# A change to a kernel

A Trainium2 kernel in raw Bass. Each change is traced through the code before it is run; then its result is given, and at the end why.

## The inputs

From the reference program:

~~~python
kernel_name = 'mk_adj_resnorm_d1_adj_r2_172529'
_drawn_inputs = setup_inputs
def setup_inputs(seed: int=0):
    np.random.seed(seed)
    _w = jnp.asarray
    def _rec_inputs():
        import jax
        import jax.numpy as jnp
        _gk = jax.random.key(seed)
        x = 7.22e-05 + 1 * jax.random.normal(jax.random.fold_in(_gk, 1), (128, 128, 512), jnp.float32)
        _w = (1.0 + jnp.arange(128, dtype=jnp.float32)) ** (-0.5)
        _w = _w / _w.mean()
        _pij = jnp.clip(0.125 * _w[:, None] * _w[None, :], 0.0, 1.0)
        _a = jax.random.uniform(jax.random.fold_in(_gk, 2), (128, 128)) < _pij
        _a = jnp.logical_or(_a, jnp.eye(128, dtype=bool))
        _af = _a.astype(jnp.float32)
        adj = _af
        return (x, adj)
    x, adj = _rec_inputs()
    def _L0_gnn_setup():
        import jax, jax.numpy as jnp
        import numpy as np
        EPS = 1e-08
        def _row_stochastic_causal(A, causal_mask):
            A = A * causal_mask
            deg = jnp.maximum(A.sum(axis=-1, keepdims=True), EPS)
            return A / deg
        key = jax.random.key(seed)
        k = jax.random.split(key, 5)
        B, N, D = (4, 1024, 512)
        s = 1.0 / np.sqrt(D)
        h = jax.random.normal(k[0], (B, N, D), dtype=jnp.float32)
        W_lang = jax.random.normal(k[1], (D, D), dtype=jnp.float32) * s
        W_grav = jax.random.normal(k[2], (D, D), dtype=jnp.float32) * s
        W_V = jax.random.normal(k[3], (D, D), dtype=jnp.float32) * s
        W_O = jax.random.normal(k[4], (D, D), dtype=jnp.float32) * s
        causal_mask = jnp.tril(jnp.ones((N, N), dtype=jnp.float32))
        gate_logit = jnp.zeros((), jnp.float32)
        log_sigma = jnp.zeros((), jnp.float32)
        return {'h': h, 'causal_mask': causal_mask, 'W_lang': W_lang, 'W_grav': W_grav, 'W_V': W_V, 'W_O': W_O, 'gate_logit': gate_logit, 'log_sigma': log_sigma}
    _L0_gnn_all = _L0_gnn_setup()
    _L0_gnn_in = {k: v for k, v in _L0_gnn_all.items() if k in ('W_lang', 'W_grav', 'W_V', 'W_O', 'gate_logit', 'log_sigma')}
    del _L0_gnn_all
    return {'x': x, 'adj': adj, 'L0_gnn_W_lang': _L0_gnn_in['W_lang'], 'L0_gnn_W_grav': _L0_gnn_in['W_grav'], 'L0_gnn_W_V': _L0_gnn_in['W_V'], 'L0_gnn_W_O': _L0_gnn_in['W_O'], 'L0_gnn_gate_logit': _L0_gnn_in['gate_logit'], 'L0_gnn_log_sigma': _L0_gnn_in['log_sigma']}
def setup_inputs(seed=0):
    import zlib
    import numpy as np
    out = dict(_drawn_inputs(seed))
    spreads = {}
    factors = {}
    for name, (base, spread) in spreads.items():
        noise = np.random.default_rng([zlib.crc32(name.encode()), seed]).standard_normal(out[name].shape)
        drawn = base * np.exp(spread * noise) if base else spread * noise
        out[name] = jnp.asarray(drawn.astype(out[name].dtype))
    for name, factor in factors.items():
        out[name] = (out[name] * factor).astype(out[name].dtype)
    return out
~~~

## The kernel

This version passes the check below. Parts that the changes do not touch are left out, as marked.

~~~python
from contextlib import ExitStack
import concourse.bass as bass
from concourse import mybir
import numpy as np
F32 = mybir.dt.float32
F32R = mybir.dt.float32r
I32 = mybir.dt.int32
ALU = mybir.AluOpType
ACT = mybir.ActivationFunctionType
AX_X = mybir.AxisListType.X
B, N, D = 128, 128, 512
P = 128
# ... lines 13 to 18 stand in the diff
LN_EPS = 1e-5
ROOT_MAGIC = float(0x5F3759DF)
NEWTON = 3
ROW_START = [sum(C - r for r in range(d)) for d in range(C)]
UBLOCKS = sum(C - d for d in range(C))
# ... lines 24 to 29 stand in the diff
        def sb(name, shape, dt=F32):
            return ctx.enter_context(nc.sbuf_tensor(name, shape, dt))
        def psum(name, shape):
            return ctx.enter_context(nc.psum_tensor(name, shape, F32))
        def sem(name):
            return ctx.enter_context(nc.semaphore(name))
# ... lines 36 to 38 left out
        wvo_lo = sb("wvo_lo", [P, C, D], F32R)
        x_nodes = [sb(f"x_nodes{i}", [P, GB, D]) for i in range(2)]
        xt_hi = [sb(f"xt_hi{i}", [P, C, GB, N], F32R) for i in range(2)]
        xt_lo = [sb(f"xt_lo{i}", [P, C, GB, N], F32R) for i in range(2)]
        t_hi = sb("t_hi", [P, C, GB, A, N], F32R)
# ... lines 44 to 50 stand in the diff
        s_l = sb("s_l", [P, GB, N])
        m_l = sb("m_l", [P, GB, N])
        d_g = sb("d_g", [P, GB, N])
        e_g = sb("e_g", [P, GB, N])
        edges = sb("edges", [P, A, GB, N])
        kt_whole = sb("kt_whole", [P, GB, N])
        kt_hi = sb("kt_hi", [P, GB, N], F32R)
        kt_lo = sb("kt_lo", [P, GB, N], F32R)
# ... lines 59 to 63 left out
        coef = sb("coef", [P, 3, A, GB])
        row_scale = sb("row_scale", [P, A, GB])
        stats = sb("stats", [P, GB, 6])
# ... lines 67 to 70 left out
        ln_root = sb("ln_root", [P, 4, GB])
        ln_bias = sb("ln_bias", [P, GB])
        ident = sb("ident", [P, P])
        off_diag = sb("off_diag", [P, P])
        adj_sb = sb("adj_sb", [P, N])
        mask = sb("mask", [P, N])
# ... lines 77 to 80 left out
        wl_raw, wg_raw, wv_raw, wo_raw = (sb(f"{n}_raw", [P, C, D]) for n in ("wl", "wg", "wv", "wo"))
        def in_raw(t, first, shape):
            n = int(np.prod(shape))
            names = "xyz"[:len(shape)]
            flat = t[:].rearrange("p c d -> p (c d)")[:, first:first + n]
            sizes = dict(zip(names, shape))
            return flat.rearrange(f"p ({' '.join(names)}) -> p {' '.join(names)}", **sizes)
# ... lines 88 to 93 stand in the diff
        def halves(t):
            flat = t[:].rearrange("p c b a n -> p (c b a n)")
            return tuple(flat[:, i * C * D:(i + 1) * C * D].rearrange("p (c d) -> p c d", c=C) for i in range(2))
# ... lines 97 to 100 left out
        ring = [psum(f"ring{i}", [P, D]) for i in range(RING)]
        xt_ps = psum("xt_ps", [P, C, N])
        gram_ps = psum("gram_ps", [P, GB, A, N])
        turn_ps = psum("turn_ps", [P, GB, N])
# ... lines 105 to 113 left out
        ones_made, mask_made = sem("ones_made"), sem("mask_made")
        mask_turned, mask_t_made = sem("mask_turned"), sem("mask_t_made")
        gate_exp, sigma_exp, scalar_step = sem("gate_exp"), sem("sigma_exp"), sem("scalar_step")
        w_hi_made, w_lo_made = sem("w_hi_made"), sem("w_lo_made")
        g_made, u_hi_made, u_lo_made = sem("g_made"), sem("u_hi_made"), sem("u_lo_made")
        wot_made, wot_hi_made, wot_lo_made = sem("wot_made"), sem("wot_hi_made"), sem("wot_lo_made")
        wvo_made, wvo_hi_made, wvo_lo_made = sem("wvo_made"), sem("wvo_hi_made"), sem("wvo_lo_made")
        x_loaded = [[sem(f"x_loaded{i}_{b}") for b in range(GB)] for i in range(2)]
        y_stored = [sem(f"y_stored{b}") for b in range(GB)]
        xt_made, t_made, v_made, o_made = sem("xt_made"), sem("t_made"), sem("v_made"), sem("o_made")
        gram_made, turned = sem("gram_made"), sem("turned")
# ... lines 125 to 131 stand in the diff
        edges_l_made, edges_g_made, degree_made = sem("edges_l_made"), sem("edges_g_made"), sem("degree_made")
# ... lines 133 to 138 stand in the diff
        ln_seed, ln_step = sem("ln_seed"), sem("ln_step")
        ln_ready, normed = sem("ln_ready"), sem("normed")
        def by_rows(w):
            return w.rearrange("(c p) d -> p c d", p=P)
        def x_loads(g, parity):
# ... lines 144 to 147 left out
        def _(sp):
            for k in range(C):
                sp.dma_start(wl_raw[:, k], w_lang[k * P:(k + 1) * P]).then_inc(wl_loaded[k], 16)
            sp.dma_start(wg_raw[:], by_rows(w_grav)).then_inc(wg_loaded, 16)
            for b in range(GB):
                sp.dma_start(x_nodes[0][:, b], x[b]).then_inc(x_loaded[0][b], 16)
            sp.dma_start(wo_raw[:], by_rows(w_o)).then_inc(wo_loaded, 16)
            sp.dma_start(wv_raw[:], by_rows(w_v)).then_inc(wv_loaded, 16)
            sp.dma_start(adj_sb[:], adj).then_inc(adj_loaded, 16)
            sp.dma_start(scalars[:, 0:1], gate_logit.partition_broadcast(P)).then_inc(gate_loaded, 16)
            sp.dma_start(scalars[:, 1:2], log_sigma.partition_broadcast(P)).then_inc(sigma_loaded, 16)
            for b in range(GB):
# ... lines 160 to 169 stand in the diff
                             allow_slow_non_contiguous=True).then_inc(scale_stored, 16)
                sp.wait_ge(scale_stored, 16 * (g + 1))
                sp.dma_start(scale_rows.rearrange("p b n -> p (b n)"),
                             scale_dram.rearrange("b n -> (b n)").partition_broadcast(P)).then_inc(scale_loaded, 16)
            def coef_to_rows(g):
                sp.wait_ge(coef_made, g + 1)
                sp.dma_start(coef_dram.rearrange("v n -> n v"), coef[:, 2].rearrange("p a b -> p (a b)"),
                             allow_slow_non_contiguous=True).then_inc(coef_stored, 16)
                sp.wait_ge(coef_stored, 16 * (g + 1))
# ... lines 179 to 202 stand in the diff
        def _(pe):
            def product(out, pairs):
                for n, (lhsT, rhs) in enumerate(pairs):
                    last = nc.tensor.matmul(out, lhsT, rhs, start=(n == 0), stop=(n == len(pairs) - 1))
                return last
            def turn_x(g, parity, b):
                pe.wait_ge(x_loaded[parity][b], x_loads(g, parity))
                for c in range(C):
                    last = nc.tensor.transpose(xt_ps[:, c], x_nodes[parity][:, b, c * P:(c + 1) * P], ident[:])
                last.then_inc(xt_made, 1)
            def project(g, parity, t):
                e, a = PROJECT_ORDER[t]
                pairs = []
# ... lines 216 to 221 left out
                product(ring[t % RING][:], pairs).then_inc(t_made, 1)
            def value(g, parity, b):
                pairs = []
                for c in range(C):
                    xh, xl = xt_hi[parity][:, c, b], xt_lo[parity][:, c, b]
                    pairs += [(xh, wvo_hi[:, c]), (xh, wvo_lo[:, c]), (xl, wvo_hi[:, c])]
# ... lines 228 to 242 stand in the diff
                last.then_inc(turned, 1)
            def projects(g, parity, after_setup=False):
                pe.wait_ge(xt_hi_made, GB * (g + 1))
                pe.wait_ge(xt_lo_made, GB * (g + 1))
                for t in range(NT):
                    if t >= RING:
                        pe.wait_ge(t_lo_made, NT * g + t - RING + 1)
                    elif after_setup:
                        pe.wait_ge(wot_lo_made, t + 1)
                    else:
                        pe.wait_ge(v_lo_made, GB * (g - 1) + t + 1)
# ... lines 254 to 257 left out
            for k in range(C):
                pe.wait_ge(w_lo_made, k + 1)
                for d in range(C):
                    own = slice(d * P, (d + 1) * P)
                    for n, (lhs, rhs) in enumerate(((wl_hi, wl_hi), (wl_hi, wl_lo), (wl_lo, wl_hi))):
                        last = nc.tensor.matmul(g_ps[0][d], lhs[:, k, own], rhs[:, k, G_FROM[d]:],
# ... lines 264 to 266 left out
            def gram_of_grav(d):
                own = slice(d * P, (d + 1) * P)
                pairs = []
# ... lines 270 to 273 left out
            def turn_wo(k):
                pe.wait_ge(u_lo_made, k + 1)
                for e in range(C):
                    last = nc.tensor.transpose(ring[k][:, e * P:(e + 1) * P], wo_raw[:, e, k * P:(k + 1) * P], ident[:])
# ... lines 278 to 294 left out
            for d in range(C):
                own = slice(d * P, (d + 1) * P)
                pairs = []
                for k in range(C):
                    pairs += [(lhs[:, k, own], rhs[:, k]) for lhs, rhs in ((wv_hi, wot_hi), (wv_hi, wot_lo), (wv_lo, wot_hi))]
                pe.wait_ge(t_lo_made, NT - RING + d + 1)
# ... lines 301 to 316 stand in the diff
                        if b == 0:
                            pe.wait_ge(wvo_lo_made, C)
                    else:
# ... lines 320 to 346 stand in the diff
                iteration(i + 1, 0)
            iteration(NG - 1, 1, last=True)
        @block.scalar
        def _(act):
            def hi_of(out, in_):
                return nc.scalar.activation(out, in_, ACT.Copy)
            def split_x(g, parity, b):
                act.wait_ge(xt_made, GB * g + b + 1)
                hi_of(xt_hi[parity][:, :, b], xt_ps[:]).then_inc(xt_hi_made, 1)
            def split_t(g, t):
                e, a = PROJECT_ORDER[t]
                act.wait_ge(t_made, NT * g + t + 1)
                hi_of(t_hi[:, e, :, a], ring[t % RING][:].rearrange("p (b n) -> p b n", b=GB)).then_inc(t_hi_made, 1)
            def split_v(g, b):
                act.wait_ge(v_made, GB * g + b + 1)
                hi_of(v_hi[:, b], ring[b][:]).then_inc(v_hi_made, 1)
# ... lines 363 to 399 left out
            for d in range(C):
                act.wait_ge(wvo_made, d + 1)
                hi_of(wvo_hi[:, d], ring[d][:]).then_inc(wvo_hi_made, 1)
            def copy_pl(g):
                act.wait_ge(gram_made, GB * (g + 1))
                act.wait_ge(diag_masked, 2 * (g + 1))
                nc.scalar.activation(p_l[:], gram_ps[:, :, 0], ACT.Copy).then_inc(pl_copied, 1)
# ... lines 407 to 436 stand in the diff
                iteration(i, 1)
# ... lines 438 to 444 stand in the diff
                return nc.vector.tensor_tensor(out, whole, hi.bitcast(F32), ALU.subtract)
            def split_x(g, parity, b):
                dve.wait_ge(xt_hi_made, GB * g + b + 1)
                lo_of(xt_lo[parity][:, :, b], xt_ps[:], xt_hi[parity][:, :, b]).then_inc(xt_lo_made, 1)
            def split_t(g, t):
                e, a = PROJECT_ORDER[t]
                dve.wait_ge(t_hi_made, NT * g + t + 1)
                lo_of(t_lo[:, e, :, a], ring[t % RING][:].rearrange("p (b n) -> p b n", b=GB), t_hi[:, e, :, a])\
                    .then_inc(t_lo_made, 1)
            def split_v(g, b):
                dve.wait_ge(v_hi_made, GB * g + b + 1)
                lo_of(v_lo[:, b], ring[b][:], v_hi[:, b]).then_inc(v_lo_made, 1)
            def over_nodes(v):
                return v.unsqueeze(2).broadcast_to([P, GB, N])
# ... lines 459 to 500 left out
            nc.vector.tensor_scalar(mix[:, 1], mix[:, 0], -1.0, 1.0, ALU.mult, ALU.add).then_inc(scalar_step, 1)
            dve.wait_ge(adj_loaded, 16)
            dve.wait_ge(ident_made, 1)
            nc.vector.tensor_scalar(off_diag[:], ident[:], -1.0, 1.0, ALU.mult, ALU.add).then_inc(off_made, 1)
            dve.wait_ge(off_made, 1)
            nc.vector.tensor_tensor(mask[:], adj_sb[:], off_diag[:], ALU.mult).then_inc(mask_made, 1)
            for t in range(NT):
                split_t(0, t)
            for d in range(C):
                dve.wait_ge(wvo_hi_made, d + 1)
# ... lines 511 to 524 stand in the diff
                dve.wait_ge(diag_made, g + 1)
                nc.vector.tensor_scalar(square[:], diag[:, :, 0], 2.0, EPS * EPS, ALU.mult, ALU.max)\
                    .then_inc(square_made, 1)
                dve.wait_ge(square_made, g + 1)
                nc.vector.tensor_scalar(square_half[:], square[:], -0.5, None, ALU.mult)
                nc.vector.tensor_scalar(root[:, 0].bitcast(I32), square[:].bitcast(I32), -0.5, ROOT_MAGIC,
                                        ALU.mult, ALU.add).then_inc(root_seed, 1)
            def make_q(g):
                dve.wait_ge(pl_copied, g + 1)
                nc.vector.tensor_tensor(q_g[:], gram_ps[:, :, 1], over_nodes(diag[:, :, 1]), ALU.subtract)\
                    .then_inc(q_made, 1)
            def add_s(g):
                dve.wait_ge(turned, 2 * g + 1)
                nc.vector.tensor_tensor(s_l[:], turn_ps[:], p_l[:], ALU.add).then_inc(s_made, 1)
            def add_d(g):
                dve.wait_ge(turned, 2 * g + 2)
                nc.vector.tensor_tensor(d_g[:], turn_ps[:], q_g[:], ALU.add).then_inc(d_made, 1)
            def edges_g(g):
                dve.wait_ge(e_made, g + 1)
                nc.vector.scalar_tensor_tensor(out=edges[:, 1], in0=e_g[:], scalar=1.0,
                                               in1=mask[:].unsqueeze(1).broadcast_to([P, GB, N]),
                                               op0=ALU.min, op1=ALU.mult).then_inc(edges_g_made, 1)
            def mask_l(g):
                dve.wait_ge(s_made, g + 1)
# ... lines 549 to 554 stand in the diff
                                               in1=mask_t[:].unsqueeze(1).broadcast_to([P, GB, N]),
                                               op0=ALU.max, op1=ALU.mult).then_inc(edges_t_made, 1)
            def edges_gt(g):
                nc.vector.scalar_tensor_tensor(out=edges_t[:, 1], in0=e_g[:], scalar=1.0,
                                               in1=mask_t[:].unsqueeze(1).broadcast_to([P, GB, N]),
                                               op0=ALU.min, op1=ALU.mult).then_inc(edges_t_made, 1)
            def coefficients(g):
                step = 4 * g
                dve.wait_ge(edges_g_made, g + 1)
                dve.wait_ge(edges_l_made, g + 1)
                nc.vector.tensor_reduce(degree[:], edges[:], AX_X, ALU.add).then_inc(degree_made, 1)
                dve.wait_ge(degree_made, g + 1)
                nc.vector.tensor_tensor(coef[:, 0], degree[:], row_scale[:], ALU.mult).then_inc(coef_step, 1)
                dve.wait_ge(coef_step, step + 1)
                nc.vector.tensor_scalar(coef[:, 1], coef[:, 0], EPS, None, ALU.max).then_inc(coef_step, 1)
                dve.wait_ge(coef_step, step + 2)
                nc.vector.reciprocal(coef[:, 0], coef[:, 1]).then_inc(coef_step, 1)
                dve.wait_ge(coef_step, step + 3)
                nc.vector.tensor_tensor(coef[:, 1], coef[:, 0], row_scale[:], ALU.mult).then_inc(coef_step, 1)
                dve.wait_ge(coef_step, step + 4)
                nc.vector.tensor_tensor(coef[:, 2], coef[:, 1], mix[:], ALU.mult).then_inc(coef_made, 1)
# ... lines 576 to 596 stand in the diff
                nc.vector.tensor_tensor(ln_part[:, 1], stats[:, :, 1], stats[:, :, 4], ALU.subtract)\
                    .then_inc(ln_part_made, 1)
                nc.vector.tensor_tensor(ln_part[:, 2], stats[:, :, 2], stats[:, :, 5], ALU.add).then_inc(ln_part_made, 1)
                dve.wait_ge(ln_part_made, step + 3)
                nc.vector.tensor_tensor(ln_part[:, 3], ln_part[:, 1], ln_part[:, 1], ALU.mult).then_inc(ln_part_made, 1)
# ... lines 602 to 605 left out
                nc.vector.scalar_tensor_tensor(out=ln_var[:], in0=ln_part[:, 3], scalar=0.25, in1=ln_part[:, 4],
                                               op0=ALU.mult, op1=ALU.add).then_inc(var_made, 1)
                dve.wait_ge(var_made, g + 1)
# ... lines 609 to 648 stand in the diff
            iteration(0, 0, first=True)
# ... lines 650 to 656 stand in the diff
            pool.wait_ge(ident_zeroed, 1)
            nc.gpsimd.affine_select(out=ident[:], in_=ident[:], compare_op=ALU.not_equal, fill=1.0, base=0,
                                    pattern=[[-1, P]], channel_multiplier=1).then_inc(ident_made, 1)
            def inverse_root(value_half, guess, out, step, base):
                for n in range(NEWTON):
# ... lines 662 to 664 left out
                    nc.gpsimd.tensor_tensor(guess[:, 1], guess[:, 0], guess[:, 0], ALU.mult).then_inc(step, 1)
                    pool.wait_ge(step, at + 1)
                    nc.gpsimd.tensor_tensor(guess[:, 2], guess[:, 1], value_half, ALU.mult).then_inc(step, 1)
                    pool.wait_ge(step, at + 2)
                    nc.gpsimd.tensor_tensor(guess[:, 1], guess[:, 2], three_halves[:], ALU.add).then_inc(step, 1)
                    pool.wait_ge(step, at + 3)
# ... lines 671 to 678 stand in the diff
                pool.wait_ge(root_seed, g + 1)
                inverse_root(square_half[:], root, row_scale[:, 0], root_step, NS * g)
            def edges_l(g):
                pool.wait_ge(mask_l_made, g + 1)
                pool.wait_ge(scale_loaded, 16 * (g + 1))
                nc.gpsimd.tensor_tensor(edges[:, 0], m_l[:], scale_rows[:], ALU.mult).then_inc(edges_l_made, 1)
            def scale_s(g):
                pool.wait_ge(s_made, g + 1)
                nc.gpsimd.tensor_tensor(s_scaled, s_l[:], row_scale[:, 0].unsqueeze(2).broadcast_to([P, GB, N]),
                                        ALU.mult).then_inc(s_scaled_made, 1)
            def scale_edges(g):
# ... lines 690 to 709 stand in the diff
    import numpy as _np
    import concourse.bacc as _bacc
# ... lines 712 to 724 left out
~~~

## The check

Each version is built for the chip and then run in the instruction-level simulator with its race detector on. The run must end, and the outputs must be finite and agree with the reference within bounds. A version can fail by a data race, a semaphore race, a deadlock, NaN or inf, wrong values, a read of memory that it has not written, or a refusal by the build. The simulator fills memory that was never written with NaN and refuses most reads of bytes that still belong to an earlier tile.

## Change 1, to the kernel above

~~~diff
--- before.py
+++ after.py
@@ -13,6 +13,7 @@
 C = D // P
 GB = 4
 NG = B // GB
+LAST = NG - 1
 A = 2
 RING = 4
 EPS = 1e-8
@@ -24,6 +25,7 @@
 G_FROM = [min(d * P, D - 256) for d in range(C)]
 PROJECT_ORDER = [(e, a) for a in range(A) for e in (3, 0, 2, 1)]
 NT = len(PROJECT_ORDER)
+GRAM_ORDER = [e for e, a in PROJECT_ORDER[:C]]
 assert (GB + NT + GB) % RING == 0 and GB == RING
 def attention_layernorm(nc, x, adj, w_lang, w_grav, w_v, w_o, gate_logit, log_sigma, y):
     with ExitStack() as ctx:
@@ -44,7 +46,6 @@
         t_lo = sb("t_lo", [P, C, GB, A, N], F32R)
         v_hi = sb("v_hi", [P, GB, D], F32R)
         v_lo = sb("v_lo", [P, GB, D], F32R)
-        y_nodes = sb("y_nodes", [P, GB, D])
         p_diag = sb("p_diag", [P, GB, A, N])
         p_l = sb("p_l", [P, GB, N])
         q_g = sb("q_g", [P, GB, N])
@@ -88,6 +89,7 @@
         s_scaled = in_raw(wg_raw, 0, [GB, N])
         scale_rows = in_raw(wg_raw, GB * N, [GB, N])
         edges_t = in_raw(wl_raw, 0, [A, GB, N])
+        y_nodes = [sb("y_nodes", [P, GB, D])[:], wo_raw[:]]
         coef_rows = in_raw(wl_raw, A * GB * N, [A, GB, N])
         scale_dram = nc.dram_tensor("scale_dram", (GB, N), F32).ap()
         coef_dram = nc.dram_tensor("coef_dram", (A * GB, N), F32).ap()
@@ -125,7 +127,7 @@
         xt_hi_made, xt_lo_made = sem("xt_hi_made"), sem("xt_lo_made")
         t_hi_made, t_lo_made = sem("t_hi_made"), sem("t_lo_made")
         v_hi_made, v_lo_made = sem("v_hi_made"), sem("v_lo_made")
-        resid_made = sem("resid_made")
+        x_copied, resid_made = sem("x_copied"), sem("resid_made")
         pl_copied, diag_masked, diag_made, q_made = sem("pl_copied"), sem("diag_masked"), sem("diag_made"), sem("q_made")
         square_made, root_seed, root_step, root_made = sem("square_made"), sem("root_seed"), sem("root_step"), sem("root_made")
         s_made, mask_l_made, d_made, e_made = sem("s_made"), sem("mask_l_made"), sem("d_made"), sem("e_made")
@@ -133,6 +135,7 @@
         scale_stored, scale_loaded = sem("scale_stored"), sem("scale_loaded")
         coef_step, coef_made = sem("coef_step"), sem("coef_made")
         coef_stored, coef_loaded = sem("coef_stored"), sem("coef_loaded")
+        scaled_l_made = sem("scaled_l_made")
         s_scaled_made, edges_t_made = sem("s_scaled_made"), sem("edges_t_made")
         scaled_made, kt_made, kt_hi_made, kt_lo_made = sem("scaled_made"), sem("kt_made"), sem("kt_hi_made"), sem("kt_lo_made")
         stats_made, ln_part_made, var_made = sem("stats_made"), sem("ln_part_made"), sem("var_made")
@@ -160,10 +163,10 @@
                 sp.dma_start(x_nodes[1][:, b], x[GB + b]).then_inc(x_loaded[1][b], 16)
             x_pairs = x.rearrange("(i q b) n d -> i q b n d", q=2, b=GB)
             y_pairs = y.rearrange("(i q b) n d -> i q b n d", q=2, b=GB)
-            def store(g, to, graphs):
-                for b in graphs:
+            def store(g, parity, to):
+                for b in range(GB):
                     sp.wait_ge(normed, GB * g + b + 1)
-                    sp.dma_start(to[b], y_nodes[:, b]).then_inc(y_stored[b], 16)
+                    sp.dma_start(to[b], y_nodes[parity][:, b]).then_inc(y_stored[b], 16)
             def scale_to_rows(g):
                 sp.wait_ge(root_step, NS * (g + 1))
                 sp.dma_start(scale_dram.rearrange("b n -> n b"), row_scale[:, 0],
@@ -179,24 +182,23 @@
                 sp.dma_start(coef_rows.rearrange("p a b n -> p (a b n)"),
                              coef_dram.rearrange("v n -> (v n)").partition_broadcast(P)).then_inc(coef_loaded, 16)
             def transfers(g, parity, y_before=None, x_after=None):
-                if y_before is not None:
-                    store(g - 1, y_before, range(0, 2))
-                scale_to_rows(g)
-                if y_before is not None:
-                    store(g - 1, y_before, range(2, GB))
-                coef_to_rows(g)
                 if x_after is not None:
                     for b in range(GB):
-                        sp.wait_ge(resid_made, GB * g + b + 1)
+                        sp.wait_ge(x_copied, GB * g + b + 1)
                         sp.dma_start(x_nodes[parity][:, b], x_after[b]).then_inc(x_loaded[parity][b], 16)
+                if g is not LAST:
+                    scale_to_rows(g)
+                    coef_to_rows(g)
+                if y_before is not None:
+                    store(g - 1, 1 - parity, y_before)
             transfers(0, 0, x_after=x_pairs[1, 0])
             with sp.Fori(0, NG // 2 - 2) as pair:
                 transfers(2 * pair + 1, 1, y_before=y_pairs[pair, 0], x_after=x_pairs[pair + 1, 1])
                 transfers(2 * pair + 2, 0, y_before=y_pairs[pair, 1], x_after=x_pairs[pair + 2, 0])
             transfers(NG - 3, 1, y_before=y_pairs[NG // 2 - 2, 0], x_after=x_pairs[NG // 2 - 1, 1])
             transfers(NG - 2, 0, y_before=y_pairs[NG // 2 - 2, 1])
-            transfers(NG - 1, 1, y_before=y_pairs[NG // 2 - 1, 0])
-            store(NG - 1, y_pairs[NG // 2 - 1, 1], range(GB))
+            transfers(LAST, 1, y_before=y_pairs[NG // 2 - 1, 0])
+            store(LAST, 1, y_pairs[NG // 2 - 1, 1])
             for b in range(GB):
                 sp.wait_ge(y_stored[b], 16 * NG)
         @block.tensor
@@ -228,15 +230,22 @@
                 product(ring[b][:], pairs).then_inc(v_made, 1)
             def gram(g, parity, b):
                 pairs = []
-                for c in range(C):
+                for c in GRAM_ORDER:
                     xh, xl = xt_hi[parity][:, c, b], xt_lo[parity][:, c, b]
                     th = t_hi[:, c, b].rearrange("p a n -> p (a n)")
                     tl = t_lo[:, c, b].rearrange("p a n -> p (a n)")
                     pairs += [(xh, th), (xh, tl), (xl, th)]
-                product(gram_ps[:, b].rearrange("p a n -> p (a n)"), pairs).then_inc(gram_made, 1)
+                out = gram_ps[:, b].rearrange("p a n -> p (a n)")
+                for n, (lhsT, rhs) in enumerate(pairs):
+                    if b == 0 and n in (0, len(pairs) - 3):
+                        pe.wait_ge(t_hi_made, NT * (g + 1) - (n == 0))
+                        pe.wait_ge(t_lo_made, NT * (g + 1) - (n == 0))
+                    last = nc.tensor.matmul(out, lhsT, rhs, start=(n == 0), stop=(n == len(pairs) - 1))
+                last.then_inc(gram_made, 1)
             def aggregate(g, b):
                 product(ring[b][:], [(kt_hi[:, b], v_hi[:, b]), (kt_hi[:, b], v_lo[:, b]),
                                      (kt_lo[:, b], v_hi[:, b])]).then_inc(o_made, 1)
+            k_last = kt_whole
             def turn(m):
                 for b in range(GB):
                     last = nc.tensor.transpose(turn_ps[:, b], m[:, b], ident[:])
@@ -301,16 +310,31 @@
                 product(ring[d][:], pairs).then_inc(wvo_made, 1)
             pe.wait_ge(mask_made, 1)
             nc.tensor.transpose(turn_ps[:, 0], mask[:], ident[:]).then_inc(mask_turned, 1)
+            def aggregates(g):
+                pe.wait_ge(kt_hi_made, g + 1)
+                pe.wait_ge(kt_lo_made, g + 1)
+                for b in range(GB):
+                    aggregate(g, b)
             def iteration(g, parity, first=False, last=False):
-                pe.wait_ge(t_hi_made, NT * (g + 1))
-                pe.wait_ge(t_lo_made, NT * (g + 1))
+                if not last:
+                    pe.wait_ge(xt_lo_made, GB * (g + 1))
+                    turn_x(g + 1, 1 - parity, 0)
                 if not first:
                     pe.wait_ge(pl_copied, g)
                     pe.wait_ge(q_made, g)
                 for b in range(GB):
                     gram(g, parity, b)
+                if not first:
+                    pe.wait_ge(v_lo_made, GB * g)
+                    aggregates(g - 1)
+                pe.wait_ge(pl_copied, g + 1)
+                if first:
+                    pe.wait_ge(mask_t_made, 1)
+                else:
+                    pe.wait_ge(d_made, g)
+                turn(p_l)
                 for b in range(GB):
-                    if not last:
+                    if not last and b:
                         pe.wait_ge(xt_lo_made, GB * (g + 1) + b)
                         turn_x(g + 1, 1 - parity, b)
                     if first:
@@ -320,27 +344,22 @@
                         pe.wait_ge(resid_made, GB * (g - 1) + b + 1)
                     value(g, parity, b)
                     if b == 0:
-                        pe.wait_ge(pl_copied, g + 1)
-                        if first:
-                            pe.wait_ge(mask_t_made, 1)
-                        else:
-                            pe.wait_ge(d_made, g)
-                        turn(p_l)
-                    if b == 1:
                         pe.wait_ge(q_made, g + 1)
                         pe.wait_ge(s_made, g + 1)
                         turn(q_g)
-                if not last:
+                    if b == 1 and last:
+                        pe.wait_ge(s_scaled_made, g + 1)
+                        pe.wait_ge(d_made, g + 1)
+                        turn(s_scaled)
+                if last:
+                    pe.wait_ge(kt_made, g + 1)
+                    pe.wait_ge(edges_l_made, g + 1)
+                    turn(k_last)
+                    pe.wait_ge(v_lo_made, GB * (g + 1))
+                    aggregates(g)
+                else:
                     for _ in projects(g + 1, 1 - parity):
                         pass
-                pe.wait_ge(kt_hi_made, g + 1)
-                pe.wait_ge(kt_lo_made, g + 1)
-                for b in range(GB):
-                    if last:
-                        pe.wait_ge(v_lo_made, GB * g + b + 1)
-                    else:
-                        pe.wait_ge(t_lo_made, NT * (g + 1) + NT - RING + b + 1)
-                    aggregate(g, b)
             iteration(0, 0, first=True)
             with pe.Fori(1, NG - 1, 2) as i:
                 iteration(i, 1)
@@ -407,30 +426,39 @@
             def exp_g(g):
                 act.wait_ge(d_made, g + 1)
                 nc.scalar.activation(e_g[:], d_g[:], ACT.Exp, scale=scalars[:, 6:7]).then_inc(e_made, 1)
-            def split_k(g):
-                act.wait_ge(kt_made, g + 1)
-                hi_of(kt_hi[:], kt_whole[:]).then_inc(kt_hi_made, 1)
-            def normalise(g, b):
+            def split_k(g, last):
+                if last:
+                    act.wait_ge(turned, 2 * g + 4)
+                else:
+                    act.wait_ge(kt_made, g + 1)
+                hi_of(kt_hi[:], turn_ps[:] if last else kt_whole[:]).then_inc(kt_hi_made, 1)
+            def normalise(g, parity, b):
                 act.wait_ge(ln_ready, g + 1)
-                nc.scalar.activation(y_nodes[:, b], y_nodes[:, b], ACT.Identity, scale=ln_root[:, 3, b:b + 1],
+                nc.scalar.activation(y_nodes[parity][:, b], y_nodes[parity][:, b], ACT.Identity, scale=ln_root[:, 3, b:b + 1],
                                      bias=ln_bias[:, b:b + 1]).then_inc(normed, 1)
             def iteration(g, parity, first=False, last=False):
+                if not last:
+                    split_x(g + 1, 1 - parity, 0)
                 copy_pl(g)
                 for b in range(GB):
-                    if not last:
+                    if not last and b:
                         split_x(g + 1, 1 - parity, b)
-                    if b == 2:
+                    if b == 1 and last:
+                        exp_g(g)
+                    if b == 2 and not last:
                         exp_g(g)
                     split_v(g, b)
-                    if not first:
-                        normalise(g - 1, b)
                 if last:
-                    split_k(g)
+                    split_k(g, last)
+                    for b in range(GB):
+                        normalise(g - 1, 1 - parity, b)
                 else:
                     for t in range(NT):
                         split_t(g + 1, t)
+                        if 1 <= t <= GB and not first:
+                            normalise(g - 1, 1 - parity, t - 1)
                         if t == 5:
-                            split_k(g)
+                            split_k(g, last)
             act.wait_ge(scalar_step, 4)
             iteration(0, 0, first=True)
             with act.Fori(1, NG - 1, 2) as i:
@@ -438,7 +466,7 @@
                 iteration(i + 1, 0)
             iteration(NG - 1, 1, last=True)
             for b in range(GB):
-                normalise(NG - 1, b)
+                normalise(LAST, 1, b)
         @block.vector
         def _(dve):
             def lo_of(out, whole, hi):
@@ -511,14 +539,13 @@
                 lo_of(wvo_lo[:, d], ring[d][:], wvo_hi[:, d]).then_inc(wvo_lo_made, 1)
             dve.wait_ge(mask_turned, 1)
             nc.vector.tensor_copy(mask_t[:], turn_ps[:, 0]).then_inc(mask_t_made, 1)
-            def mask_diagonal(g):
-                for half in range(2):
-                    graphs = slice(2 * half, 2 * half + 2)
-                    dve.wait_ge(gram_made, GB * g + 2 * half + 2)
-                    nc.vector.tensor_tensor(p_diag[:, graphs].rearrange("p b a n -> p (b a) n"),
-                                            gram_ps[:, graphs].rearrange("p b a n -> p (b a) n"),
-                                            ident[:].unsqueeze(1).broadcast_to([P, 2 * A, N]), ALU.mult)\
-                        .then_inc(diag_masked, 1)
+            def mask_diagonal(g, half):
+                graphs = slice(2 * half, 2 * half + 2)
+                dve.wait_ge(gram_made, GB * g + 2 * half + 2)
+                nc.vector.tensor_tensor(p_diag[:, graphs].rearrange("p b a n -> p (b a) n"),
+                                        gram_ps[:, graphs].rearrange("p b a n -> p (b a) n"),
+                                        ident[:].unsqueeze(1).broadcast_to([P, 2 * A, N]), ALU.mult)\
+                    .then_inc(diag_masked, 1)
             def diagonal(g):
                 dve.wait_ge(diag_masked, 2 * (g + 1))
                 nc.vector.tensor_reduce(diag[:], p_diag[:], AX_X, ALU.add).then_inc(diag_made, 1)
@@ -549,6 +576,11 @@
                 nc.vector.scalar_tensor_tensor(out=m_l[:], in0=s_l[:], scalar=0.0,
                                                in1=mask[:].unsqueeze(1).broadcast_to([P, GB, N]),
                                                op0=ALU.max, op1=ALU.mult).then_inc(mask_l_made, 1)
+            def edges_l_last(g):
+                dve.wait_ge(turned, 2 * g + 3)
+                nc.vector.scalar_tensor_tensor(out=edges[:, 0], in0=turn_ps[:], scalar=0.0,
+                                               in1=mask[:].unsqueeze(1).broadcast_to([P, GB, N]),
+                                               op0=ALU.max, op1=ALU.mult).then_inc(edges_l_made, 1)
             def edges_lt(g):
                 dve.wait_ge(s_scaled_made, g + 1)
                 nc.vector.scalar_tensor_tensor(out=edges_t[:, 0], in0=s_scaled, scalar=0.0,
@@ -576,21 +608,25 @@
             def sum_k(g):
                 dve.wait_ge(scaled_made, g + 1)
                 nc.vector.tensor_tensor(kt_whole[:], edges_t[:, 0], edges_t[:, 1], ALU.add).then_inc(kt_made, 1)
-            def split_k(g):
+            def sum_k_last(g):
+                dve.wait_ge(coef_made, g + 1)
+                nc.vector.tensor_tensor(edges[:, 0], edges[:, 0], over_nodes(coef[:, 2, 0]), ALU.mult)\
+                    .then_inc(scaled_l_made, 1)
+                dve.wait_ge(scaled_l_made, 1)
+                dve.wait_ge(scaled_made, g + 1)
+                nc.vector.tensor_tensor(kt_whole[:], edges[:, 0], edges[:, 1], ALU.add).then_inc(kt_made, 1)
+            def split_k(g, last=False):
                 dve.wait_ge(kt_hi_made, g + 1)
-                lo_of(kt_lo[:], kt_whole[:], kt_hi[:]).then_inc(kt_lo_made, 1)
-            def residual(g, parity, first):
-                for b in range(GB):
-                    dve.wait_ge(o_made, GB * g + b + 1)
-                    if not first:
-                        dve.wait_ge(y_stored[b], 16 * g)
-                    nc.vector.tensor_tensor(y_nodes[:, b], ring[b][:], x_nodes[parity][:, b], ALU.add)\
-                        .then_inc(resid_made, 1)
-                    if b:
-                        dve.wait_ge(resid_made, GB * g + b)
-                        nc.vector.bn_stats(stats[:, b - 1], y_nodes[:, b - 1]).then_inc(stats_made, 1)
-                dve.wait_ge(resid_made, GB * (g + 1))
-                nc.vector.bn_stats(stats[:, GB - 1], y_nodes[:, GB - 1]).then_inc(stats_made, 1)
+                lo_of(kt_lo[:], turn_ps[:] if last else kt_whole[:], kt_hi[:]).then_inc(kt_lo_made, 1)
+            def residual(g, parity, b):
+                dve.wait_ge(o_made, GB * g + b + 1)
+                dve.wait_ge(x_copied, GB * g + b + 1)
+                nc.vector.tensor_tensor(y_nodes[parity][:, b], ring[b][:], y_nodes[parity][:, b], ALU.add)\
+                    .then_inc(resid_made, 1)
+            def bn(g, parity, b):
+                dve.wait_ge(resid_made, GB * g + b + 1)
+                nc.vector.bn_stats(stats[:, b], y_nodes[parity][:, b]).then_inc(stats_made, 1)
+            def layernorm_start(g):
                 dve.wait_ge(stats_made, GB * (g + 1))
                 step = 5 * g
                 nc.vector.tensor_tensor(ln_part[:, 0], stats[:, :, 1], stats[:, :, 4], ALU.add).then_inc(ln_part_made, 1)
@@ -609,40 +645,78 @@
                 nc.vector.tensor_scalar(ln_var_half[:], ln_var[:], -0.5, None, ALU.mult)
                 nc.vector.tensor_scalar(ln_root[:, 0].bitcast(I32), ln_var[:].bitcast(I32), -0.5, ROOT_MAGIC,
                                         ALU.mult, ALU.add).then_inc(ln_seed, 1)
-            def iteration(g, parity, first=False, last=False):
-                mask_diagonal(g)
+            def iteration(g, parity, first=False):
+                before = None if first else (g - 1, 1 - parity)
+                split_x(g + 1, 1 - parity, 0)
+                mask_diagonal(g, 0)
+                mask_diagonal(g, 1)
+                if before:
+                    residual(*before, 0)
+                diagonal(g)
+                if before:
+                    residual(*before, 1)
+                make_q(g)
+                add_s(g)
+                if before:
+                    residual(*before, 2)
+                split_v(g, 0)
+                add_d(g)
+                split_x(g + 1, 1 - parity, 1)
+                if before:
+                    residual(*before, 3)
+                mask_l(g)
+                split_v(g, 1)
+                edges_lt(g)
+                split_x(g + 1, 1 - parity, 2)
+                if before:
+                    bn(*before, 0)
+                    bn(*before, 1)
+                edges_g(g)
+                split_v(g, 2)
+                split_x(g + 1, 1 - parity, 3)
+                coefficients(g)
+                split_v(g, 3)
+                if before:
+                    bn(*before, 2)
+                    bn(*before, 3)
+                    layernorm_start(*before[:1])
+                for t in range(NT):
+                    split_t(g + 1, t)
+                    if t == 1:
+                        edges_gt(g)
+                    if t == 5:
+                        sum_k(g)
+                split_k(g)
+            def last_iteration(g, parity):
+                before = (g - 1, 1 - parity)
+                mask_diagonal(g, 0)
+                mask_diagonal(g, 1)
+                diagonal(g)
+                residual(*before, 0)
+                residual(*before, 1)
+                make_q(g)
+                add_s(g)
+                residual(*before, 2)
+                split_v(g, 0)
+                add_d(g)
+                residual(*before, 3)
+                bn(*before, 0)
+                split_v(g, 1)
+                edges_g(g)
+                edges_l_last(g)
+                coefficients(g)
+                sum_k_last(g)
+                split_v(g, 2)
+                split_v(g, 3)
+                for b in range(1, GB):
+                    bn(*before, b)
+                split_k(g, last=True)
+                layernorm_start(*before[:1])
                 for b in range(GB):
-                    if not last:
-                        split_x(g + 1, 1 - parity, b)
-                    if b == 0:
-                        diagonal(g)
-                        make_q(g)
-                        add_s(g)
-                    if b == 3:
-                        edges_g(g)
-                        if last:
-                            coefficients(g)
-                    split_v(g, b)
-                    if b == 1:
-                        add_d(g)
-                        mask_l(g)
-                    if b == 2:
-                        edges_lt(g)
-                if last:
-                    edges_gt(g)
-                    sum_k(g)
-                    split_k(g)
-                else:
-                    coefficients(g)
-                    for t in range(NT):
-                        split_t(g + 1, t)
-                        if t == 1:
-                            edges_gt(g)
-                        if t == 5:
-                            sum_k(g)
-                        if t == 6:
-                            split_k(g)
-                residual(g, parity, first)
+                    residual(g, parity, b)
+                    bn(g, parity, b)
+                dve.wait_ge(ln_ready, g)
+                layernorm_start(g)
             dve.wait_ge(scalar_step, 6)
             dve.wait_ge(mask_made, 1)
             dve.wait_ge(mask_t_made, 1)
@@ -650,7 +724,7 @@
             with dve.Fori(1, NG - 1, 2) as i:
                 iteration(i, 1)
                 iteration(i + 1, 0)
-            iteration(NG - 1, 1, last=True)
+            last_iteration(LAST, 1)
         @block.gpsimd
         def _(pool):
             nc.gpsimd.memset(ident[:], 0.0).then_inc(ident_zeroed, 1)
@@ -671,8 +745,17 @@
                     nc.gpsimd.tensor_tensor(out if n == NEWTON - 1 else guess[:, 0], guess[:, 0], guess[:, 1],
                                             ALU.mult).then_inc(step, 1)
                 pool.wait_ge(step, base + NS)
-            def layernorm_factors(g):
+            def copy_x(g, parity, to_stored=True):
+                for b in range(GB):
+                    pool.wait_ge(xt_made, GB * g + b + 1)
+                    if to_stored:
+                        pool.wait_ge(y_stored[b], 16 * (g - 1))
+                    nc.gpsimd.tensor_tensor(y_nodes[parity][:, b], x_nodes[parity][:, b],
+                                            row_scale[:, 1, 0:1].broadcast_to([P, D]), ALU.mult).then_inc(x_copied, 1)
+            def layernorm_factors(g, first=False):
                 pool.wait_ge(ln_seed, g + 1)
+                if not first:
+                    pool.wait_ge(normed, GB * g)
                 inverse_root(ln_var_half[:], ln_root, ln_root[:, 3], ln_step, NS * g)
                 nc.gpsimd.tensor_tensor(ln_bias[:], ln_mean[:], ln_root[:, 3], ALU.mult).then_inc(ln_ready, 1)
             def node_scale(g):
@@ -690,20 +773,32 @@
                 pool.wait_ge(edges_t_made, 2 * (g + 1))
                 pool.wait_ge(coef_loaded, 16 * (g + 1))
                 nc.gpsimd.tensor_tensor(edges_t, edges_t, coef_rows, ALU.mult).then_inc(scaled_made, 1)
+            def scale_last(g):
+                pool.wait_ge(coef_made, g + 1)
+                nc.gpsimd.tensor_tensor(edges[:, 1], edges[:, 1], coef[:, 2, 1].unsqueeze(2).broadcast_to([P, GB, N]),
+                                        ALU.mult).then_inc(scaled_made, 1)
             pool.wait_ge(ones_made, 2)
-            def iteration(g, first=False):
-                if not first:
-                    layernorm_factors(g - 1)
+            def iteration(g, parity, before=2, last=False):
+                copy_x(g, parity, to_stored=before == 2)
                 node_scale(g)
                 scale_s(g)
-                edges_l(g)
-                scale_edges(g)
-            iteration(0, first=True)
-            with pool.Fori(1, NG - 1, 2) as i:
-                iteration(i)
-                iteration(i + 1)
-            iteration(NG - 1)
-            layernorm_factors(NG - 1)
+                if last:
+                    scale_last(g)
+                    layernorm_factors(g - 1)
+                else:
+                    edges_l(g)
+                    if before:
+                        layernorm_factors(g - 1, first=before == 1)
+                    scale_edges(g)
+            pool.wait_ge(wot_made, C)
+            iteration(0, 0, before=0)
+            iteration(1, 1, before=1)
+            with pool.Fori(2, LAST - 1, 2) as i:
+                iteration(i, 0)
+                iteration(i + 1, 1)
+            iteration(LAST - 1, 0)
+            iteration(LAST, 1, last=True)
+            layernorm_factors(LAST)
 _INS = ["x", "adj", "L0_gnn_W_lang", "L0_gnn_W_grav", "L0_gnn_W_V", "L0_gnn_W_O", "L0_gnn_gate_logit",
         "L0_gnn_log_sigma"]
 def kernel(**inputs):
~~~

### Trace

1. Hunks in order.
 - `LAST`, `GRAM_ORDER`: constants, 31 and (3,0,2,1).
 - `y_nodes` becomes two buffers, one new tile of the old size and `wo_raw[:]`.
 - Semaphores `x_copied` and `scaled_l_made` are added.
 - SP: x reload waits on `x_copied`; group 31 skips the scale and coef round trips; `store` takes a parity and goes last.
 - PE: gram order with waits inside the chain; aggregates of g-1 move into iteration g; early `turn_x`; `turn(s_scaled)` and `turn(k_last)` in the last iteration.
 - ACT: `split_k` reads `turn_ps` in the last group; `normalise` moves among the `split_t`.
 - DVE: reordered; `edges_l_last`, `sum_k_last` added; residual reads `y_nodes`.
 - Pool: `copy_x`, `scale_last`; `layernorm_factors` moves after `edges_l` and waits on `normed`.

2. `wo_raw` is [P, C, D] = [128,4,512], equal to [P, GB, D], in F32, and `y_nodes` only changes its place of allocation, so space is unchanged. Is the weight dead at the first write? Its reader printed is `turn_wo`. Pool runs `pool.wait_ge(wot_made, C)` before any `copy_x`. The increment of `wot_made` is in left-out lines; its name and its use on ACT-side counts fit one per `turn_wo(k)`. The printed `in_raw` aliases use wg and wl only. Nothing printed contradicts it.

3. `copy_x` multiplies by `row_scale[:, 1, 0:1]`. Is that one and written? `coefficients` multiplies both edge kinds by `row_scale[:]`, so half 1 is already read there, and `inverse_root` writes only half 0. The memset is left out; `pool.wait_ge(ones_made, 2)` stands before. Operands are SBUF only, legal on GpSimd.

4. x buffer reuse. SP reloads `x_nodes[parity][:, b]` after `x_copied >= 4g+b+1`. Readers are `turn_x(g)` (Pool waited `xt_made >= 4g+b+1`) and `copy_x` itself. Residual no longer reads x. This closes.

5. y buffer reuse. `copy_x(g)` overwrites the buffer of g-2 after `y_stored[b] >= 16*(g-1)`. Groups 0..g-2 are g-1 stores, so the count fits: g=2 waits 16, g=31 waits 480. Groups 0 and 1 pass `to_stored=False`, and need no store. Can `store(g-1)` supply part of that count, since the Trainium skill's DMA page warns that two DMAs in flight on one semaphore can mix? `store(g-1)` waits `normed`, which waits `ln_ready >= g`, which Pool gives in iteration g after `copy_x(g)` has passed its four waits. So no. At the end SP waits the full 512, which needs every increment.

6. Residual: `dve.wait_ge(x_copied, GB*g+b+1)` and `o_made` precede the in-place add; bn waits `resid_made`; normalise waits `ln_ready`; the store waits `normed`. The chain is complete.

7. Ring banks. Iteration g writes ring[b] by `aggregates(g-1)`; the preceding contents are t=4..7 of projects(g). Gram's wait `t_lo_made >= 8(g+1)` at b=0, n=9 precedes it in PE order. Value(g,b) waits `resid_made >= 4(g-1)+b+1`. Projects(g+1) wait `v_lo_made >= 4g+t+1`. For g=31 `aggregates(31)` waits `v_lo_made >= 128`. Closed.

8. Gram: there are 12 pairs. n=0 waits NT*(g+1)-1, i.e. 7 at g=0; n=9 waits 8. The one unfinished projection at 7 is PROJECT_ORDER[7] = (1, a=1), and c=1 is last in `GRAM_ORDER`, at n=9..11. So no early read of `t_hi`/`t_lo`. No other matmul enters the two gram banks inside the chain. `pl_copied` and `q_made` at g guard the readers of the old gram.

9. xt buffers: `split_x(g+1)` overwrites data of g-1 read by gram, projects and value of g-1. It needs `xt_made` from `turn_x(g+1,0)`, issued on PE after all of those; the Trainium skill's TensorE page says matmuls complete in program order. `xt_ps` is guarded by `xt_lo_made >= 4(g+1)+b`, for g=0, b=0: 4, given by the setup.

10. v and kt: `split_v(g)` follows value(g), which follows `aggregates(g-1)` on PE. `split_k(g)` on ACT follows `split_t(g+1,5)`, whose projection is later than those aggregates. Closed.

11. Deadlock in a middle trip g. DVE's residual(g-1,0..2) need aggregates, which need `kt_lo_made >= g` from the end of DVE iteration g-1. split_v(g,0) needs value(g,0), needing only residual 0. add_d needs `turned 2g+2`, after value 0, `q_made` and `s_made`, both already issued. PE b=2 needs split_x(1); value 3 needs residual 3, before `mask_l`. turn_x(3) needs split_x(2) after `edges_lt`, which needs Pool's `scale_s`, which needs `root_seed` and the older store. ACT's exp_g at b=2 needs add_d only. ACT normalise(g-1) after split_t(1) needs `ln_ready g`: Pool runs it after `edges_l(g)`, with DVE's `layernorm_start` issued before any split_t, and `normed >= 4(g-1)` from the preceding ACT iteration. `scale_edges` needs `edges_gt` at t=1 and coef rows; SP reaches those after only x copies and the scale round trip, because `store(g-1)` comes later. No cycle.

12. Layernorm scratch: DVE's `layernorm_start(g-1)` overwrites what `layernorm_factors(g-2)` read. That Pool call precedes `scale_edges(g-1)`, and DVE's `sum_k(g-1)` waited `scaled_made >= g`. Does an in-order assumption on Pool matter, given the warning that its cores drift? An instruction's completion joins all eight cores, `inverse_root` waits its last step, and the remaining `ln_bias` read precedes on the same cores. Between the two last calls DVE waits `ln_ready >= 31`. `ln_root[:, 3]` and `ln_bias` are guarded by `normed >= GB*g`, 124 for group 31.

13. Last group, `turn_ps`: `turned` goes 63 (p_l), 64 (q_g), 65 (s_scaled), 66 (k_last). Before 65 PE waits `d_made >= 32` and `s_scaled_made >= 32`. edges_l_last waits 2*31+3 = 65. Before 66 PE waits `edges_l_made >= 32` and `kt_made >= 32`. ACT waits 66, DVE waits `kt_hi_made >= 32`. So never two engines in that bank. `edges_l_made` has increments from Pool (31) and DVE (the 32nd); DVE's coefficients(30) waited 31, so they are ordered.

14. Last group, values: s is p transposed plus p, so symmetric. The transpose of s_scaled gives s[i,j]*scale[j], as `scale_rows` did. K = edges times the row coefficient; Pool scales edges[:,1] after `coef_made`, DVE scales edges[:,0] and waits `scaled_l_made`, `scaled_made >= 32`, then sums; its transpose is kt. Coefficients already hold `mix`. `lo_of` takes one PSUM input, legal.

15. Last group, progress: ACT split_v0, then exp_g (add_d follows split_v0 on DVE), split_v1..3, split_k. PE values 2 and 3 need residuals 2 and 3, issued on DVE before edges. DVE's `bn` 1..3, split_k, layernorm_start(30), residual(31) meet `aggregates(31)`. Pool's scale_last waits `coef_made`, then factors(30), then factors(31). SP: `g is not LAST` is false only for the call given `LAST` itself. It ends.

16. Weighing: no fault found. The riskiest new access is the write of `y_nodes[parity]` in `copy_x`, closed by the `y_stored` count of step 5, with `wo_raw` released by `wot_made`. Residual doubt is in left-out lines (the `wot_made` and `ones_made` increments). The forecast is a pass.

Verdict before the run: it passes the check (chance of passing: 87 in 100).

### Result

The version passed the check.

## Why change 1 passed

A near version was refused by the build:

~~~text
AssertionError: tensor_tensor on nc.gpsimd: max with in0 dt.float32, in1 dt.float32 and out dt.float32 has no Pool-engine datapath: with a floating-point out the Pool engine runs only pow, or add, subtract and mult on floating-point inputs (neuron-cc: NCC_IBIR766 "the Pool engine only supports pow/add/subtract/mult for float TensorTensor", or NCC_IXCG966 / NCC_IXCG083 when in0 is a 32- or 64-bit integer); use nc.vector.tensor_tensor
  line 728, in attention_layernorm: @block.gpsimd
  line 794, in _: iteration(0, 0, before=0)
  line 782, in iteration: copy_x(g, parity, to_stored=before == 2)
[cut]
~~~

From that version to this one:

~~~diff
--- before.py
+++ after.py
@@ -751,6 +751,6 @@
                     if to_stored:
                         pool.wait_ge(y_stored[b], 16 * (g - 1))
-                    nc.gpsimd.tensor_tensor(y_nodes[parity][:, b], x_nodes[parity][:, b], x_nodes[parity][:, b],
-                                            ALU.max).then_inc(x_copied, 1)
+                    nc.gpsimd.tensor_tensor(y_nodes[parity][:, b], x_nodes[parity][:, b],
+                                            row_scale[:, 1, 0:1].broadcast_to([P, D]), ALU.mult).then_inc(x_copied, 1)
             def layernorm_factors(g, first=False):
                 pool.wait_ge(ln_seed, g + 1)
~~~

The copy of x out of `x_nodes` had to become a float instruction that the Pool engine can run. The near version wrote `y_nodes[parity][:, b]` as the `ALU.max` of `x_nodes[parity][:, b]` with itself. That is a correct copy on paper, but the build refused it: the message says that with a floating-point output Pool `tensor_tensor` runs only pow, or add, subtract and mult on floating-point inputs. Its traceback, as far as it is printed before the cut, leads to `copy_x(g, parity, to_stored=before == 2)`, in the first `iteration(0, 0, before=0)`.

The only differing lines replace the maximum by `ALU.mult` with `row_scale[:, 1, 0:1].broadcast_to([P, D])`. Mult is on the list, and `scale_s` and `edges_l` already use it in F32 on Pool. The deciding rule comes from the message.

The product is a copy only if that element holds one. Of `row_scale`, `inverse_root` writes only `row_scale[:, 0]`, and `pool.wait_ge(ones_made, 2)` comes first; the write of the other half is in left-out lines, so the passing outputs are the evidence for it.

Reuse of the buffer is kept right by `pool.wait_ge(y_stored[b], 16 * (g - 1))`. A run without that wait: not run.

On a chip. No chip run of this version is shown, and a pass in the simulator leaves that open.

The trace in hindsight. The forecast was right. Step 3 meets the deciding instruction, but calls it legal because its operands lie in SBUF and does not test the operation; the near version had SBUF operands too and was refused. Steps 5 and 13 hold on recount: 16 * 30 = 480 for group 31, and `turned` runs 63 to 66. Steps 2 and 3 rest on left-out increments of `wot_made` and `ones_made`; the simulator pass settles both doubts for this check.

To carry over. When a copy is moved to the Pool engine as a float `tensor_tensor`, check the operation as well as the operands' memory: by the message, maximum is refused and mult is accepted. If the second factor stands for one, find who writes it and what orders that write first.
